# A change to a kernel

A Trainium2 kernel in raw Bass for eight cores. Each change is traced through the code before it is run; then its result is given, and at the end why.

## The inputs

From the reference program:

~~~python
kernel_name = 'mk_adaln_d1_jaxref_1024_43c8be'
def setup_inputs(seed: int = 0):
    np.random.seed(seed)
    _w = jnp.asarray
    def _L0_attn_setup():
        import jax, jax.numpy as jnp
        import numpy as np
        D_MODEL, N_HEADS, N_KV, HEAD_DIM, D_LAT = (1024, 8, 2, 128, 32)
        N_REP = N_HEADS // N_KV
        B, T = (2, 2048)
        key = jax.random.key(seed)
        ks = jax.random.split(key, 8)
        s = lambda fan_in: 1.0 / np.sqrt(fan_in)
        return {'x': jax.random.normal(ks[0], (B, T, D_MODEL), jnp.float32), 'wq': jax.random.normal(ks[1], (D_MODEL, N_HEADS * HEAD_DIM), jnp.float32) * s(D_MODEL), 'wk_down': jax.random.normal(ks[2], (D_MODEL, N_KV * D_LAT), jnp.float32) * s(D_MODEL), 'wv_down': jax.random.normal(ks[3], (D_MODEL, N_KV * D_LAT), jnp.float32) * s(D_MODEL), 'wk_up': jax.random.normal(ks[4], (D_LAT, HEAD_DIM), jnp.float32) * s(D_LAT), 'wv_up': jax.random.normal(ks[5], (D_LAT, HEAD_DIM), jnp.float32) * s(D_LAT), 'wo': jax.random.normal(ks[6], (N_HEADS * HEAD_DIM, D_MODEL), jnp.float32) * s(N_HEADS * HEAD_DIM)}
    _L0_attn_in = _L0_attn_setup()
    def _L0_ffn_setup():
        import jax, jax.numpy as jnp
        import numpy as np
        TOP_K = 2
        key = jax.random.key(seed)
        ks = jax.random.split(key, 8)
        B, T, D, H, E = (2, 2048, 1024, 512, 8)
        s = 1.0 / np.sqrt(D)
        return {'x': jax.random.normal(ks[0], (B, T, D), dtype=jnp.float32), 'W_g': jax.random.normal(ks[1], (D, E), dtype=jnp.float32) * s, 'W_gate': jax.random.normal(ks[2], (E, D, H), dtype=jnp.float32) * s, 'W_up': jax.random.normal(ks[3], (E, D, H), dtype=jnp.float32) * s, 'W_down': jax.random.normal(ks[4], (E, H, D), dtype=jnp.float32) * (1.0 / np.sqrt(H)), 'W_shared_gate': jax.random.normal(ks[5], (D, H), dtype=jnp.float32) * s, 'W_shared_up': jax.random.normal(ks[6], (D, H), dtype=jnp.float32) * s, 'W_shared_down': jax.random.normal(ks[7], (H, D), dtype=jnp.float32) * (1.0 / np.sqrt(H))}
    _L0_ffn_in = _L0_ffn_setup()
    _L0_c = _w((lambda *s: np.random.randn(*s).astype(np.float32) * 0.05)(8, 1024))
    _L0_wmod = _w((lambda *s: np.random.randn(*s).astype(np.float32) * 0.05)(1024, 6 * 1024) * (1024 ** -0.5))
    _d = {
        "L0_attn_x": _L0_attn_in["x"],
        "L0_attn_wq": _L0_attn_in["wq"],
        "L0_attn_wk_down": _L0_attn_in["wk_down"],
        "L0_attn_wv_down": _L0_attn_in["wv_down"],
        "L0_attn_wk_up": _L0_attn_in["wk_up"],
        "L0_attn_wv_up": _L0_attn_in["wv_up"],
        "L0_attn_wo": _L0_attn_in["wo"],
        "L0_ffn_W_g": _L0_ffn_in["W_g"],
        "L0_ffn_W_gate": _L0_ffn_in["W_gate"],
        "L0_ffn_W_up": _L0_ffn_in["W_up"],
        "L0_ffn_W_down": _L0_ffn_in["W_down"],
        "L0_ffn_W_shared_gate": _L0_ffn_in["W_shared_gate"],
        "L0_ffn_W_shared_up": _L0_ffn_in["W_shared_up"],
        "L0_ffn_W_shared_down": _L0_ffn_in["W_shared_down"],
        "L0_c": _L0_c,
        "L0_wmod": _L0_wmod,
    }
    _x0 = _d["L0_attn_x"]
    _d["L0_attn_x"] = jax.random.normal(jax.random.fold_in(jax.random.key(seed), 1), (8, 2048, 1024), dtype=_x0.dtype)
    del _x0
    return _d
~~~

## The kernel

This version passes the check below. Parts that the changes do not touch are left out, as marked.

~~~python
import numpy as np
import ml_dtypes
from contextlib import ExitStack
import concourse.bass as bass
import concourse.mybir as mybir
from concourse.bass_utils import run_bass_kernel_spmd
F32 = mybir.dt.float32
BF16 = mybir.dt.bfloat16
AX = mybir.AxisListType.X
ALU = mybir.AluOpType
ACT = mybir.ActivationFunctionType
T = 2048
D = 1024
# ... lines 14 to 16 left out
E = 8
NE = E + 1
HE = 512
# ... lines 20 to 23 left out
NXR = 8
NT = T // 128
NR = 39
# ... lines 27 to 33 left out
def unit_span(u):
    c, p, j = UNITS[u]
    lo = max(512 * c, 128 * j)
# ... lines 37 to 42 stand in the diff
def prep_turn(c):
    return [("tr", c, q) for q in range(4)]
def prep_project(c):
# ... lines 46 to 50 left out
def post(i):
    ahead = [("ldx", i + 2)] if i + 2 < NT else []
    return [ahead + [("out", i, 0), ("out", i, 1)], [("stat", i)], [("n", i)], [("xr", i)], [("rt", i)]]
# ... lines 54 to 61 left out
def spread(units, pieces):
    s, k = [], 0
    for n, u in enumerate(units):
        s.append(u)
# ... lines 66 to 69 left out
def weave(main, extra):
    s, k = [], 0
    for n, x in enumerate(main):
        s.append(x)
        is_open = x[0] == "pj" and x[3] < 3
        while k < len(extra) * (n + 1) // len(main) and not (is_open and extra[k][0] in ("mr", "wo")):
            s.append(extra[k])
            k += 1
# ... lines 78 to 85 stand in the diff
        s.append(("u", u))
        for back in (3,):
            v = u - back
            if v >= 0 and UNITS[v][2] == 4 * UNITS[v][0] + 3:
                s.append(("nz", UNITS[v][0], UNITS[v][1]))
    return s
def merge(units, pieces):
    heads = []
    for x in units:
        if x[0] == "u":
            heads.append([x])
        else:
            heads[-1].append(x)
# ... lines 99 to 105 left out
def merge_early(units, first, n, second):
    heads = []
    for x in units:
        if x[0] == "u":
            heads.append([x])
        else:
            heads[-1].append(x)
    cut = sum(len(h) for h in heads[:n])
    return merge(units[:cut], first) + merge(units[cut:], second)
SLOT = {t: t % 4 if t < 12 else t % 2 for t in range(NT)}
EARLIER = {t: [b for b in range(t) if SLOT[b] == SLOT[t]] for t in range(NT)}
USES = [sum(SLOT[t] == k for t in range(NT)) for k in range(4)]
def shared_tile(t):
    s = [("g", t)]
    if t:
        s.append(("at", t - 1))
    s.append(("u2", t))
    if t + 1 < NT:
        s.append(("xt", t + 1))
    if t:
        s.append(("dn", t - 1))
    if t + 3 < NT:
        s.append(("lh", t + 3))
    if 2 < t + 2 < 14:
        s.append(("ly", t + 2))
    if t in (13, 14):
        s.append(("ly", t + 1))
    return s
def routed_tile(t):
    s = [("g", t), ("at", t - 1), ("u2", t)]
    if t + 1 < NT + NR:
        s.append(("xt", t + 1))
    if t + 3 < NT + NR:
# ... lines 139 to 146 stand in the diff
    s += [("ma", 0, 0), ("wup", 0)] + [("ma", 0, k) for k in range(1, 8)] + [("mc", 0)]
    for dc in range(NDC + 1):
        if dc < NDC:
            s.append(("wqt", dc))
        if dc:
            s.append(("wqf", dc - 1))
    s += prep_rows(0) + [("ma", 1, k) for k in range(8)] + [("mc", 1)]
    sums = [[("ma", m, k) for k in range(8)] for m in range(6)]
    rows = [[("mr", m, 0), ("mr", m, 1)] for m in range(6)]
# ... lines 156 to 159 left out
    f = with_weights(f, [("lwo", h) for h in range(8)] + loads((15, 16, 17), UPP))
    s += merge_early(attention(0), f, 11, with_weights(rows[2] + fold, loads((16, 17), LOW)))
    f = weave(weave(prep_turn(2) + prep_project(2), sums[3] + rows[3]), prep_rows(3))
    f = with_weights(f, loads((18, 19), LOW) + loads((8, 9), LOW))
    s += merge_early(attention(1), f, 21, with_weights(sums[4] + rows[4], loads((10, 11), LOW)))
    f = weave(prep_turn(3) + prep_project(3), sums[5] + rows[5])
    f = with_weights(f, loads((12, 13, 14, 15), LOW) + loads((20, 21), LOW))
    f += [("ldx", 0), ("ldx", 1)] + with_weights(post_run(range(0, 3)), loads((22, 23), LOW) + loads((6, 14), UPP))
    s += merge(attention(2), f)
    f = with_weights(post_run(range(3, 12)), loads(range(8), LOW) + loads((0,), UPP))
# ... lines 170 to 172 left out
    f = weave(f, w) + loads((12, 13), UPP)
# ... lines 174 to 181 left out
    s.append(("xt", 0))
    early = loads((20, 21, 22, 4, 5), UPP)
    late = loads((7, 9, 10, 11, 18, 19, 8, 23, 1, 2, 3), UPP)
    for t in range(NT):
# ... lines 186 to 190 left out
            s += [("s_c", 0), ("s_d", 0)]
        if t == 7:
            s.append(("s_e", 0))
# ... lines 194 to 208 stand in the diff
    rings = ((0, 1, 2, 3, 4, 5, 6, 7), (6, 7), (2, 3))
    phase, n, at = 0, 0, {}
    for x in sched:
# ... lines 212 to 215 left out
        if x[0] in ("wup", "wqt", "wqf", "mc", "mr", "wo", "tr", "kn", "qn", "out", "xr", "rt") or (x[0] == "pj" and x[3] == 0):
            at[x] = rings[phase][n % len(rings[phase])]
            n += 1
            if x[0] == "pj":
                for k in range(1, 4):
                    at[x[:3] + (k,)] = at[x]
    return at
def build_program():
    nc = bass.Bass("TRN2", target_bir_lowering=False, dynamic_dma_scratch_size=8192)
# ... lines 225 to 232 left out
    dwgate = nc.dram_tensor("w_gate", [E, D, HE], F32, kind="ExternalInput")
    dwup = nc.dram_tensor("w_up", [E, D, HE], F32, kind="ExternalInput")
    dwdown = nc.dram_tensor("w_down", [E, HE, D], F32, kind="ExternalInput")
    dwsg = nc.dram_tensor("w_sg", [D, HE], F32, kind="ExternalInput")
    dwsu = nc.dram_tensor("w_su", [D, HE], F32, kind="ExternalInput")
    dwsd = nc.dram_tensor("w_sd", [HE, D], F32, kind="ExternalInput")
# ... lines 239 to 262 left out
    with ctx:
        def sb(name, shape, dt):
            return nc.alloc_sbuf_tensor(name, shape, dt)
        def sem(name):
            return ctx.enter_context(nc.semaphore(name))
# ... lines 268 to 282 stand in the diff
        wupT = high("wupT", [128, 2, 32], BF16, 3, 2560)
        k2 = high("k2", [128, 512], BF16, 3, 2688)
        wq_aug = [high("wq_aug%d" % h, [128, 4, 4, 128], BF16, 4 + h) for h in range(2)]
        xTr = [high("xTr%d" % k, [128, NDC, 128], BF16, 4, 2048 * k) for k in range(2)]
        h2o = high("h2o", [128, 2, D], BF16, 5)
# ... lines 288 to 296 left out
        sa_col = high("sa_col", [128, 8], F32, 9, 4000)
        ca_col = high("ca_col", [128, 8], F32, 9, 4032)
# ... lines 299 to 305 stand in the diff
        rsg = high("rsg", [128, 512], F32, 12, 2048)
# ... lines 307 to 313 stand in the diff
        lg = high("lg", [128, NT, E], F32, 23, 2048)
        wg_bf = high("wg_bf", [128, NDC, 8], BF16, 23, 2560)
        st_bn = high("st_bn", [128, 2, 2, 6], F32, 23, 2688)
        st_mv = high("st_mv", [128, NT, 2], F32, 23, 2784)
# ... lines 318 to 327 left out
        gbv = at("gbv", [128, D], BF16, 196608)
        identb = at("identb", [128, 128], BF16, 198656)
        iota = at("iota", [128, 128], BF16, 198912)
        tri = at("tri", [128, 128], BF16, 199168)
        onesb = at("onesb", [128, 128], BF16, 199424)
        lane_c = at("lane_c", [128, 6], F32, 199680)
        idx_g = at("idx_g", [128, NR], mybir.dt.int32, 199712)
        idx_s = at("idx_s", [128, 2, NR], mybir.dt.int32, 199168)
        w_slot = at("w_slot", [128, NR], F32, 200032)
        w_addr = at("w_addr", [128, NR], mybir.dt.int32, 200192)
        xg = at("xg", [128, 2, D], BF16, 200448)
        xT = [at("xT%d" % k, [128, NDC, 128], BF16, 204544 + 2048 * k) for k in range(2)]
        silu_s = at("silu_s", [128, HE], BF16, 208640)
        act_s = at("act_s", [128, HE], BF16, 209664)
        actT = at("actT", [128, 2, 4, 128], BF16, 210688)
        yb = at("yb", [128, 2, D], F32, 212736)
# ... lines 344 to 359 left out
        r_ex = high("r_ex", [128, 3, NR], F32, 8, 3168)
        nb = at("nb", [128, 4, D], BF16, 212736)
        pT = at("pT", [128, 4, 2, 512], BF16, 200448)
        h_rows = [xg[:, 0, :], xg[:, 1, :]] + [high("h_rows%d" % k, [128, D], BF16, 1, 2048 * (k - 2))[:, :] for k in (2, 3)]
        y_rows = [yb[:, 0, :], yb[:, 1, :]] + [high("y_rows%d" % k, [128, D], F32, k)[:, :] for k in (2, 3)]
        nln = at("nln", [8, 512], F32, 208640)
        bbf = at("bbf", [8, 512], BF16, 210688)
        rl = at("rl", [128, 512], F32, 208640)
        rr = at("rr", [128, 512], F32, 210688)
        sp = [ctx.enter_context(nc.psum_tensor("sp%d" % i, [128, 2, 512], F32)) for i in range(2)]
# ... lines 370 to 373 left out
        d_x = [sem("d_x%d" % k) for k in range(NXR)]
# ... lines 375 to 387 left out
        d_ws, d_w7 = sem("d_ws"), sem("d_w7")
        d_wm = [sem("d_w_" + m) for m in ("gate", "up", "down")]
# ... lines 390 to 392 left out
        p_proj, p_nrm = sem("p_proj"), sem("p_nrm")
        p_s, p_pv, p_out = sem("p_s"), sem("p_pv"), sem("p_out")
        p_xr, p_rt, p_rank, p_map = sem("p_xr"), sem("p_rt"), sem("p_rank"), sem("p_map")
        p_xt, p_g, p_u, p_at, p_dn = sem("p_xt"), sem("p_g"), sem("p_u"), sem("p_at"), sem("p_dn")
        v_self, v_init = sem("v_self"), sem("v_init")
        p_row, v_row = sem("p_row"), sem("v_row")
        v_macc, v_mod, v_wup, v_wo = sem("v_macc"), sem("v_mod"), sem("v_wup"), sem("v_wo")
# ... lines 400 to 425 left out
        with nc.Block() as block:
            @block.sync
            def _(sync):
                wmod_k = dwmod.ap().rearrange("(p k) n -> k p n", k=8)
                def load_mod(m):
                    for k in range(8):
                        if m:
                            sync.wait_ge(v_macc, 8 * (m - 1) + k + 1)
                        sync.dma_start(out=wm[:, k, 0:D], in_=wmod_k[k, :, D * MCOL[m]:D * (MCOL[m] + 1)]
                                       ).then_inc(d_mod[k], 16)
                def load_x1(i):
                    if i >= NXR:
                        sync.wait_ge(*n1_done(i - NXR))
                    sync.dma_start(out=xr[:, i % NXR, 0:D], in_=dx[128 * i:128 * (i + 1), :]).then_inc(d_x[i % NXR], 16)
# ... lines 440 to 458 left out
                def store_h2(i):
                    sync.wait_ge(v_h2, i + 1)
                    sync.dma_start(out=d_h2[128 * i:128 * (i + 1), :], in_=h2o[:, i % 2, :]).then_inc(d_h2w[i % 2], 16)
# ... lines 462 to 485 left out
                for item in SCHED:
                    kind, n = item[0], item[1]
# ... lines 488 to 508 left out
            def _(gpsimd):
# ... lines 510 to 513 left out
                for dc in range(NDC):
                    gpsimd.dma_start(out=wq_in[:, dc // 2, D * (dc % 2):D * (dc % 2 + 1)], in_=wq_k[dc]).then_inc(d_wq[dc], 16)
                def load_wo(h):
                    gpsimd.dma_start(out=wo_in[:, h // 2, D * (h % 2):D * (h % 2 + 1)],
                                     in_=dwo[128 * h:128 * (h + 1), :]).then_inc(d_wo[h // 4], 16)
                def factors(c):
                    gs = slice(4 * c, 4 * c + 4)
# ... lines 521 to 527 left out
                    gpsimd.tensor_tensor(st_l[:, gs, 3:4], st_l[:, gs, 0:1], st_l[:, gs, 2:3],
                                         ALU.mult).then_inc(g_rs1, 1)
                def rstd(i):
                    gpsimd.wait_ge(v_mv, i + 1)
                    gpsimd.tensor_tensor(st_mv[:, i, 1:2], st_mv[:, i, 1:2], lane_c[:, 3:4], ALU.pow).then_inc(g_rstd, 1)
                def normalise1(i):
                    if i < 4:
                        return
                    gpsimd.wait_ge(g_rs1, 2 * (i // 4) + 2)
# ... lines 537 to 552 stand in the diff
                        gpsimd.wait_ge(p_xt, 12)
                    elif k in (2, 3):
                        gpsimd.wait_ge(d_y[k], 16 * USES[k])
# ... lines 556 to 575 left out
                        gpsimd.wait_ge(p_mod, 2)
                    elif k in (20, 21):
                        gpsimd.wait_ge(d_x1[k - 18], 16 * (NT // NX))
# ... lines 579 to 604 stand in the diff
                    for q in range(4):
                        hot = r_map[q][:, :, 2, :]
                        for k in range(3):
                            part = r_hi[:, k, 8 * q:8 * q + 8, None].to_broadcast([128, 8, NR])
                            gpsimd.tensor_tensor(r_map[q][:, :, 3 + k, :], hot, part, ALU.mult).then_inc(g_part, 1)
                def gather(t):
# ... lines 611 to 616 left out
                    gpsimd.indirect_dma_start(xg[:, t % 2, :], None, d_h2[:, :],
                                              bass.IndirectOffsetOnAxis(ap=idx_g[:, r:r + 1], axis=0)
                                              ).then_inc(d_xg[t % 2], 16)
                dy_half = dy.ap().rearrange("t (h c) -> (t h) c", h=2)
                def add_routed(t):
# ... lines 622 to 625 left out
                    for dch in range(2):
                        cols = slice(512 * dch, 512 * (dch + 1))
# ... lines 628 to 630 left out
                        gpsimd.indirect_dma_start(dy_half[:, :], bass.IndirectOffsetOnAxis(ap=idx_s[:, dch, r:r + 1], axis=0),
                                                  yb[:, t % 2, cols], None, compute_op=ALU.add
                                                  ).then_inc(d_sc[dch], 16)
# ... lines 634 to 640 stand in the diff
                        scale_wsd(n)
                    elif kind == "rs":
                        factors(n)
# ... lines 644 to 654 left out
            def _(pe):
# ... lines 656 to 668 left out
                def wq_transpose(dc):
# ... lines 670 to 672 left out
                    for h in range(8):
                        t = pe.transpose(psb[b][:, 128 * h:128 * (h + 1)],
                                         wq_in[:, dc // 2, D * (dc % 2) + 128 * h:D * (dc % 2) + 128 * (h + 1)], identb[:])
# ... lines 676 to 688 left out
                def mod_columns(m):
                    pe.wait_ge(v_macc, 8 * (m + 1))
# ... lines 691 to 697 left out
                def mod_rows(m, dch):
                    pe.wait_ge(v_macc, 8 * (m + 1))
# ... lines 700 to 704 left out
                def wo_fold(grp, dch):
# ... lines 706 to 710 left out
                    for n, h in enumerate((2 * grp, 4 + 2 * grp, 2 * grp + 1, 5 + 2 * grp)):
                        t = pe.matmul(ps[b][32 * n:32 * n + 32, :], wupT[:, 1, :],
                                      wo_in[:, h // 2, D * (h % 2) + 512 * dch:D * (h % 2) + 512 * (dch + 1)],
# ... lines 714 to 728 left out
                def project(c, r, part):
# ... lines 730 to 746 left out
                    if part == 3:
                        t.then_inc(p_proj, 1)
# ... lines 749 to 765 left out
                def scores(u):
# ... lines 767 to 776 left out
                    for hh in range(2):
                        dst = sp[u % 2][:, hh, 0:w]
                        rows = slice(64 * hh, 64 * hh + 64)
                        t = pe.matmul(dst, k_aug[rows, 128 * j:128 * (j + 1)], q_aug[rows, c % 2, q0:q0 + w],
                                      start=True, stop=True)
                    if j >= 4 * c:
                        for hh in range(2):
                            t = pe.matmul(sp[u % 2][:, hh, 0:128], identb[:], masked[:], start=False, stop=True,
# ... lines 785 to 814 left out
                def router_transpose(i):
                    pe.wait_ge(v_h2, i + 1)
                    b = XB[("xr", i)]
# ... lines 818 to 824 stand in the diff
                    pe.wait_ge(v_xr, i + 1)
                    b = XB[("rt", i)]
# ... lines 827 to 832 left out
                def rank():
                    pe.wait_ge(v_top, 1)
                    claim(3)
                    cols = r_sx[:].rearrange("p a b -> p (a b)")
                    end = E * (NT + 1)
                    pe.matmul(ps[3][:, 0:end], onesb[:], cols[:, 0:end], start=True, stop=False)
                    for n in range(2, NT + 1):
                        pe.matmul(ps[3][:, E * n:end], onesb[:], cols[:, E:E + end - E * n],
                                  start=False, stop=False, skip_group_check=True)
                    t = pe.matmul(ps[3][:, 0:end], tri[:], cols[:, E:E + end], start=False, stop=True)
# ... lines 843 to 855 left out
                w_reg, w_place, w_twice = [None, None], [None, None], [None, None]
                def x_transpose(t):
                    if t < NT:
                        pe.wait_ge(d_hg[SLOT[t]], 16 * (len(EARLIER[t]) + 1))
                        rows = h_rows[SLOT[t]]
                    else:
                        pe.wait_ge(d_xg[t % 2], 16 * ((t - NT) // 2 + 1))
                        rows = xg[:, t % 2, :]
                    claim(4)
                    for dc in range(NDC):
                        m = pe.transpose(psb[4][:, 128 * dc:128 * (dc + 1)], rows[:, 128 * dc:128 * (dc + 1)], identb[:])
                    m.then_inc(p_xt, 1)
# ... lines 868 to 877 stand in the diff
                def load_place(t):
                    k = t % 2
                    if w_place[k] is not None:
                        pe.free_register(w_twice[k])
# ... lines 882 to 897 stand in the diff
                    claim(0)
                    for dc in range(NDC):
                        m = expert_mm(t, ps[0][:, :], xT[t % 2][:, dc, :], dc, dc == 0, dc == NDC - 1)
                    m.then_inc(p_g, 1)
# ... lines 902 to 908 stand in the diff
                    m.then_inc(p_u, 1)
                    freed[1] = (v_act, t + 1)
                def act_transpose(t):
                    pe.wait_ge(v_act, t + 1)
                    claim(5)
                    for hc in range(4):
                        m = pe.transpose(psb[5][:, 128 * hc:128 * (hc + 1)], act_s[:, 128 * hc:128 * (hc + 1)],
                                         identb[:])
                    m.then_inc(p_at, 1)
                    freed[5] = (a_aT, t + 1)
                def down(t):
                    pe.wait_ge(a_aT, t + 1)
# ... lines 921 to 927 stand in the diff
                            m = expert_mm(t, ps[6 + dch][:, :], actT[:, t % 2, hc, :],
                                          16 + 2 * hc + dch, hc == 0, hc == 3)
                        m.then_inc(p_dn, 1)
                        freed[6 + dch] = (v_y, 2 * t + dch + 1)
                for item in SCHED:
                    kind, n = item[0], item[1]
# ... lines 934 to 941 left out
                    elif kind == "mr":
                        mod_rows(n, item[2])
                    elif kind == "wo":
                        wo_fold(n, item[2])
                    elif kind == "tr":
                        norm_transpose(n, item[2])
                    elif kind == "pj":
                        project(n, item[2], item[3])
# ... lines 950 to 959 left out
                    elif kind == "out":
                        out(n, item[2])
                    elif kind == "xr":
# ... lines 963 to 975 left out
                    elif kind == "at":
# ... lines 977 to 980 left out
            def _(vec):
                done = [0]
                def then(inst):
                    done[0] += 1
                    inst.then_inc(v_self, 1)
                    vec.wait_ge(v_self, done[0])
                def mod_sum(m, k):
                    vec.wait_ge(d_mod[k], 16 * (m + 1))
                    if k == 0:
# ... lines 990 to 997 left out
                        t = vec.tensor_scalar(acc[m][:], wm[:, k, 0:D], c_si32[:, k:k + 1], None, ALU.mult)
                    else:
                        vec.wait_ge(v_macc, 8 * m + k)
                        t = vec.scalar_tensor_tensor(acc[m][:], wm[:, k, 0:D], c_si32[:, k:k + 1], acc[m][:],
                                                     ALU.mult, ALU.add)
                    t.then_inc(v_macc, 1)
# ... lines 1004 to 1015 left out
                def mod_rows(m, dch):
# ... lines 1017 to 1021 left out
                    cols = slice(512 * dch, 512 * (dch + 1))
                    row = ps[XB[("mr", m, dch)]]
                    if m in (2, 5):
# ... lines 1025 to 1029 left out
                        vec.scalar_tensor_tensor(gbv[:, cols], rsg[:, :], -1.0, rfac[:, :], ALU.add,
                                                 ALU.mult).then_inc(v_row, 1)
                    elif m == 3:
                        vec.tensor_scalar_add(ca1[:, cols], row, 1.0).then_inc(v_row, 1)
                    else:
                        vec.tensor_copy(sab[:, cols], row).then_inc(v_row, 1)
                def wo_fold(grp, dch):
                    vec.wait_ge(v_row, 2)
                    cols = slice(512 * dch, 512 * (dch + 1))
                    vec.wait_ge(p_wo, 2 * grp + dch + 1)
                    vec.tensor_tensor(wo_pk[:, grp, cols], ps[XB[("wo", grp, dch)]], gbv[:, cols], ALU.mult).then_inc(v_wo, 1)
                def stats(i):
                    vec.wait_ge(d_x[i % NXR], 16 * (i // NXR + 1))
# ... lines 1043 to 1049 left out
                def hT_copy(c, q):
# ... lines 1051 to 1055 left out
                    vec.tensor_scalar(hT_at(dc, 512 * c, 512), psb[XB[("tr", c, q)]][:, 512:1024], ca_col[:, dc:dc + 1],
                                      sa_col[:, dc:dc + 1], ALU.mult, ALU.add).then_inc(v_hT, 1)
                def q_slot(c, r):
                    return q_aug[:, c % 2, 512 * r:512 * (r + 1)]
                def project(c, r):
                    if r not in (1, 3, 5):
                        return
                    vec.wait_ge(p_proj, 6 * c + PRO[r])
# ... lines 1064 to 1071 left out
                def k_square(c):
# ... lines 1073 to 1076 left out
                    vec.tensor_tensor(k2[:], ks, ks, ALU.mult).then_inc(v_k2, 1)
                def q_square(c):
# ... lines 1079 to 1084 left out
                    qs = q_aug[:, c % 2, 0:T]
                    vec.tensor_tensor(q2[:].rearrange("p a b -> p (a b)"), qs, qs, ALU.mult).then_inc(v_q2, 1)
# ... lines 1087 to 1093 left out
                def divide(c, p):
# ... lines 1095 to 1098 left out
                    vec.tensor_tensor(z_sb[p // 2][ro:ro + 64, 512 * c:512 * (c + 1)], ps[4 + p % 2][0:64, :],
                                      rr[64:128, :], ALU.mult).then_inc(v_z, 1)
                def out(i, dch):
                    if dch == 0:
                        vec.wait_ge(d_xw[i % NX], 16 * (i // NX + 1))
                    cols = slice(512 * dch, 512 * (dch + 1))
                    vec.wait_ge(p_out, 2 * i + dch + 1)
                    vec.tensor_tensor(xw[i % NX][:, cols], xw[i % NX][:, cols], ps[XB[("out", i, dch)]],
                                      ALU.add).then_inc(v_x1, 1)
                def stat(i):
# ... lines 1109 to 1111 left out
                    then(vec.bn_aggr(st_mv[:, i, :], st_bn[:, i % 2, :, :].rearrange("p a b -> p (a b)")))
                    vec.tensor_scalar_add(st_mv[:, i, 1:2], st_mv[:, i, 1:2], EPS).then_inc(v_mv, 1)
                def normalise(i):
                    if i == 0:
                        vec.wait_ge(v_row, 6)
                        vec.wait_ge(p_nrm, 8)
                        vec.wait_ge(p_proj, 24)
# ... lines 1119 to 1121 left out
                    vec.scalar_tensor_tensor(lnt[:], xw[i % NX][:], st_mv[:, i, 0:1], ca1[:], ALU.subtract,
                                             ALU.mult).then_inc(v_ln, 1)
                    if i >= 2:
                        vec.wait_ge(d_h2w[i % 2], 16 * (i // 2))
# ... lines 1126 to 1132 stand in the diff
                    if i == 0:
                        vec.wait_ge(p_proj, 24)
                    if i >= 2:
                        vec.wait_ge(p_rt, i - 1)
                    vec.tensor_copy(xTr[i % 2][:].rearrange("p a b -> p (a b)"), psb[XB[("xr", i)]]).then_inc(v_xr, 1)
# ... lines 1138 to 1148 left out
                def top_two():
                    e8 = r_cnt[:, 3, :]
                    vec.memset(r_sx[:], 0.0)
                    then(vec.tensor_scalar_add(e8, iota[:, 0:E], -float(E)))
# ... lines 1153 to 1155 left out
                    then(vec.tensor_tensor(r_p[:], r_p[:], per_tile(r_m[:]), ALU.mult))
                    for k, sel in enumerate((r_s1, r_s2)):
                        then(vec.reduce_max(r_w[:, k, :], r_p[:], axis=AX))
                        then(vec.tensor_tensor(r_v[:], r_p[:], per_tile(r_w[:, k, :]), ALU.is_ge))
                        then(vec.tensor_tensor(r_v[:], r_v[:], e8[:, None, :].to_broadcast([128, NT, E]), ALU.mult))
                        then(vec.tensor_reduce(r_n[:], r_v[:], AX, ALU.min))
                        then(vec.tensor_tensor(sel[:], r_v[:], per_tile(r_n[:]), ALU.is_equal))
                        if k == 0:
                            then(vec.scalar_tensor_tensor(r_p[:], sel[:], -2.0, r_p[:], ALU.mult, ALU.add))
                    vec.tensor_tensor(r_sx[:, 1:NT + 1, :], r_s1[:], r_s2[:], ALU.add).then_inc(v_top, 1)
                def one_hots():
# ... lines 1167 to 1169 left out
                    tiles, first, last = r_cnt[:, 0, :], r_cnt[:, 1, :], r_cnt[:, 2, :]
# ... lines 1171 to 1183 left out
                    then(vec.tensor_tensor(r_lt[:], r_lt[:], tiles[:, None, :].to_broadcast([128, E, E]), ALU.mult))
                    then(vec.reduce_sum(first, r_lt[:], axis=AX))
                    then(vec.tensor_tensor(last, first, tiles, ALU.add))
                    then(vec.scalar_tensor_tensor(r_slot[:], first[:, None, :].to_broadcast([128, NT, E]), 128.0,
                                                  ps[3][:, 0:E * NT].rearrange("p (a b) -> p a b", b=E),
                                                  ALU.mult, ALU.add))
                    for k, sel in enumerate((r_s1, r_s2)):
                        then(vec.tensor_tensor(sel[:], sel[:], r_slot[:], ALU.mult))
# ... lines 1192 to 1203 left out
                    for q in range(4):
                        vec.tensor_tensor(r_map[q][:, :, 1, :], r_map[q][:, :, 2, :],
                                          iota[:, 8 * (q % 2):8 * (q % 2) + 8, None].to_broadcast([128, 8, NR]),
                                          ALU.mult)
# ... lines 1208 to 1212 left out
                def slot_tables():
                    last = r_cnt[:, 2, :]
                    vec.wait_ge(p_map, 1)
                    then(vec.tensor_copy(r_mp[:].rearrange("p a b -> p (a b)"), ps[2][:, 0:NV * NR]))
                    then(vec.scalar_tensor_tensor(r_tok[:], r_mp[:, 1, :], 128.0, r_mp[:, 0, :], ALU.mult, ALU.add))
                    vec.tensor_copy(idx_g[:], r_tok[:])
                    then(vec.tensor_scalar(r_pad[:], r_mp[:, 2, :], lane_c[:, 2:3], lane_c[:, 1:2],
                                           ALU.mult, ALU.add))
                    then(vec.tensor_tensor(r_pad[:], r_pad[:], r_tok[:], ALU.add))
                    vec.tensor_scalar_mul(idx_s[:, 0, :], r_pad[:], 2.0)
                    then(vec.tensor_scalar(idx_s[:, 1, :], r_pad[:], 2.0, 1.0, ALU.mult, ALU.add))
                    then(vec.tensor_tensor(r_pad[:], r_mp[:, 3, :], r_mp[:, 4, :], ALU.add))
                    vec.tensor_tensor(w_slot[:], r_pad[:], r_mp[:, 5, :], ALU.add)
# ... lines 1226 to 1235 stand in the diff
                    vec.wait_ge(a_silu, t + 1)
                    vec.wait_ge(p_u, t + 1)
                    if t:
                        vec.wait_ge(p_at, t)
                    vec.tensor_tensor(act_s[:], ps[1][:, :], silu_s[:], ALU.mult).then_inc(v_act, 1)
                def down(t):
# ... lines 1242 to 1247 left out
                    for dch in range(2):
                        cols = slice(512 * dch, 512 * (dch + 1))
                        if r > 1:
                            vec.wait_ge(d_sc[dch], 16 * (r - 1))
                        vec.wait_ge(p_dn, 2 * t + dch + 1)
                        if t < NT:
                            row = y_rows[SLOT[t]][:, cols]
                            vec.tensor_tensor(row, row, ps[6 + dch][:, :], ALU.add).then_inc(v_y, 1)
                        else:
                            vec.scalar_tensor_tensor(yb[:, t % 2, cols], ps[6 + dch][:, :], w_slot[:, r:r + 1],
                                                     gbv[:, cols], ALU.mult, ALU.mult).then_inc(v_y, 1)
# ... lines 1259 to 1267 left out
                for item in SCHED:
                    kind, n = item[0], item[1]
                    if kind == "ma":
                        mod_sum(n, item[2])
# ... lines 1272 to 1275 left out
                    elif kind == "mr":
                        mod_rows(n, item[2])
                    elif kind == "wo":
                        wo_fold(n, item[2])
                    elif kind == "st":
                        stats(n)
                    elif kind == "tr":
                        hT_copy(n, item[2])
                    elif kind == "pj" and item[3] == 3:
                        project(n, item[2])
# ... lines 1286 to 1291 left out
                    elif kind == "nz":
                        divide(n, item[2])
                    elif kind == "out":
                        out(n, item[2])
# ... lines 1296 to 1299 left out
                    elif kind == "xr":
# ... lines 1301 to 1316 left out
            def _(act):
# ... lines 1318 to 1321 left out
                act.dma_start(out=identb[:], in_=d_identb[:, :]).then_inc(d_id, 16)
# ... lines 1323 to 1353 left out
                def project(c, r):
                    if r not in (4, 0, 2):
                        return
                    act.wait_ge(p_proj, 6 * c + PRO[r])
# ... lines 1358 to 1408 left out
                def act_copy(t):
                    act.wait_ge(p_at, t + 1)
                    if t >= 2:
                        act.wait_ge(p_dn, 2 * (t - 1))
# ... lines 1413 to 1482 left out
~~~

## The check

Each version is built for the chip and then run in the instruction-level simulator with its race detector on. The run must end, and the outputs must be finite and agree with the reference within bounds. A version can fail by a data race, a semaphore race, a deadlock, NaN or inf, wrong values, a read of memory that it has not written, or a refusal by the build. The simulator fills memory that was never written with NaN and refuses most reads of bytes that still belong to an earlier tile.

## Change 1, to the kernel above

~~~diff
--- before.py
+++ after.py
@@ -37,6 +37,10 @@
     return lo, 512 * (c + 1) - lo
 def phys(e):
     return 0 if e == E else (e + 1) % 8
+SLOT_ELEMS = 3 * D * HE // 128
+def held(region):
+    s = region // 6
+    return (E if s == 0 else s - 1), region % 6
 def prep_rows(c):
     s = [("st", i) for i in range(4 * c, 4 * c + 4)] + [("rs", c)]
     return s + [("n1", i) for i in range(4 * c, 4 * c + 4)]
@@ -78,8 +82,9 @@
     return s + extra[k:]
 def with_weights(s, w):
     return spread(s, w) if w else s
-def loads(pages, experts):
-    return [("w", e, k) for k in pages for e in experts if not (e == E and k >= 16)]
+LOW, UPP = 0, 24
+def loads(pages, half):
+    return [("w", half + k) for k in pages if held(half + k) not in ((E, 4), (E, 5))]
 def attention(c):
     s = []
     for u in range(units_to(c), units_to(c + 1)):
@@ -139,8 +144,6 @@
         s.append(("gat", t + 3))
     s.append(("dn", t - 1))
     return s
-LOW = (8, 0, 1, 2)
-UPP = (3, 4, 5, 6)
 def schedule():
     s = [("ml", 0)] + [("lx", i) for i in range(4)] + [("ml", 1)] + [("lx", i) for i in range(4, 8)] + [("ml", 2)] + [("lx", i) for i in range(8, 12)]
     s += [("ml", 3)] + [("lx", i) for i in range(12, 16)] + [("ml", 4), ("ml", 5)]
@@ -194,15 +197,15 @@
         if t == 8:
             s.append(("s_f", 0))
         if t >= 8:
-            s += late[:7]
-            del late[:7]
+            s += late[:2]
+            del late[:2]
     s += [("gat", NT), ("gat", NT + 1), ("xt", NT), ("gat", NT + 2)]
-    last = [("w", 7, k) for k in range(24)]
+    last = [("w7", q) for q in range(6)]
     for t in range(NT, NT + NR):
         s += routed_tile(t)
-        if t > NT:
-            s += last[:2]
-            del last[:2]
+        if (t - NT) % 2:
+            s += last[:1]
+            del last[:1]
     s += [("at", NT + NR - 1), ("dn", NT + NR - 1)]
     return s
 def banks(sched):
@@ -268,15 +271,18 @@
         base, _top = nc.bump_sbuf(220800)
         def at(name, shape, dt, off):
             return nc.alloc_sbuf_tensor_at(name, shape, dt, offset=base + off)
-        w_k = [at("w_%d" % k, [128, 8, 512], BF16, 8192 * k) for k in range(24)]
+        w_k = [at("w_%d" % k, [128, 7 * SLOT_ELEMS + HE], BF16, 1024 * k) for k in range(24)]
+        w_r = [at("w_r%d" % r, [128, 4 * HE], BF16, 4096 * r) for r in range(48)]
+        def w_of(k, e):
+            return w_k[k][:, SLOT_ELEMS * phys(e):SLOT_ELEMS * phys(e) + HE]
         def low(name, shape, dt, page, off=0):
-            return at(name, shape, dt, 8192 * page + off)
+            return at(name, shape, dt, 4096 * (LOW + page) + off)
         def high(name, shape, dt, page, off=0):
-            return at(name, shape, dt, 8192 * page + 4096 + off)
-        wm = low("wm", [128, 8, 2 * D], F32, 0)
-        xr = low("xr", [128, NXR, 2 * D], F32, 8)
-        hT = low("hT", [128, 8, 4 * D], BF16, 16)
-        q_aug = high("q_aug", [128, 2, 4 * D], BF16, 0)
+            return at(name, shape, dt, 4096 * (UPP + page) + off)
+        wm = low("wm", [128, 8, D], F32, 0)
+        xr = low("xr", [128, NXR, D], F32, 8)
+        hT = low("hT", [128, 8, 2 * D], BF16, 16)
+        q_aug = high("q_aug", [128, 2, 2 * D], BF16, 0)
         k_aug = high("k_aug", [128, T], BF16, 2)
         va = high("va", [128, 16, 64], BF16, 3)
         ones32 = high("ones32", [128, 128], F32, 3, 2048)
@@ -299,7 +305,7 @@
         knm = high("knm", [8, 2, 4], F32, 9, 4064)
         wqT = high("wqT", [128, 2, 8, 128], BF16, 10)
         wo_pk = high("wo_pk", [128, 2, D], BF16, 10)
-        wq_in = high("wq_in", [128, 4, 4 * D], BF16, 11)
+        wq_in = high("wq_in", [128, 4, 2 * D], BF16, 11)
         q2 = high("q2", [128, 4, 512], BF16, 11)
         lnt = high("lnt", [128, D], F32, 11)
         wsd_in = [high("wsd_in%d" % k, [128, 512], F32, 12 + k) for k in range(2)]
@@ -307,7 +313,7 @@
         rfac = high("rfac", [128, 512], F32, 13, 2048)
         wk_in = high("wk_in", [128, NDC, 64], BF16, 16)
         wku_s = high("wku_s", [32, 2, 128], F32, 15)
-        wo_in = high("wo_in", [128, 4, 4 * D], BF16, 18)
+        wo_in = high("wo_in", [128, 4, 2 * D], BF16, 18)
         xw = [high("xw%d" % k, [128, D], F32, 18 + k) for k in range(NX)]
         ca1 = high("ca1", [128, D], F32, 22)
         sab = high("sab", [128, D], BF16, 23)
@@ -537,16 +543,29 @@
                     gpsimd.wait_ge(p_tr, 4 * (i // 4))
                     gpsimd.tensor_scalar(nb[:, i % 4, :], xr[:, i % NXR, 0:D], st_l[:, i, 2:3], st_l[:, i, 3:4],
                                          ALU.mult, ALU.add).then_inc(g_n1, 1)
-                def weights(e, k):
-                    if e in (8, 0, 1, 2):
+                def fetch(region, e, q):
+                    if q < 4:
+                        side, src = q // 2, (dwsg, dwsu)[q // 2] if e == E else (dwgate, dwup)[q // 2][e]
+                        rows = src.rearrange("(p k) n -> p k n", k=8)[:, 4 * (q % 2):4 * (q % 2) + 4, :]
+                        dst = w_r[region][:].rearrange("p (k n) -> p k n", k=4)
+                    else:
+                        side = 2
+                        rows = dwdown[e].rearrange("(c p) n -> p c n", p=128)[:, 2 * (q % 2):2 * (q % 2) + 2, :]
+                        dst = w_r[region][:].rearrange("p (c n) -> p c n", c=2)
+                    done = d_ws if e == E else d_w7 if e == 7 else d_wm[side]
+                    gpsimd.dma_start(out=dst, in_=rows).then_inc(done, 16)
+                def weights_last(q):
+                    gpsimd.wait_ge(p_dn, 2 * NT)
+                    fetch(q, 7, q)
+                def weights(region):
+                    k = region % 24
+                    if region < UPP:
                         if k < 8:
                             gpsimd.wait_ge(v_macc, 48)
                         elif k < 16:
                             gpsimd.wait_ge(*n1_done(k))
                         else:
                             gpsimd.wait_ge(p_proj, 6 * ((k - 16) // 2 + 1))
-                    elif e == 7:
-                        gpsimd.wait_ge(p_dn, 2 * NT)
                     elif k == 0:
                         gpsimd.wait_ge(p_s, units_to(3))
                     elif k == 1:
@@ -579,26 +598,14 @@
                         gpsimd.wait_ge(v_ln, NT)
                     elif k == 22:
                         gpsimd.wait_ge(v_ln, NT)
-                    rows = slice(128 * (k % 8), 128 * (k % 8 + 1))
-                    if k < 8:
-                        src, done = (dwsg if e == E else dwgate[e])[rows, :], d_wm[0]
-                    elif k < 16:
-                        src, done = (dwsu if e == E else dwup[e])[rows, :], d_wm[1]
-                    else:
-                        hc, dch = (k - 16) // 2, k % 2
-                        src, done = dwdown[e, 128 * hc:128 * (hc + 1), 512 * dch:512 * (dch + 1)], d_wm[2]
-                    if e == E:
-                        done = d_ws
-                    elif e == 7:
-                        done = d_w7
-                    gpsimd.dma_start(out=w_k[k][:, phys(e), :], in_=src).then_inc(done, 16)
+                    fetch(region, *held(region))
                 def scale_wsd(n):
                     if n == 0:
-                        gpsimd.wait_ge(p_proj, 24)
+                        gpsimd.wait_ge(v_macc, 48)
                         gpsimd.wait_ge(v_row, 8)
                     gpsimd.wait_ge(d_wsd[n % 2], 16 * (n // 2 + 1))
                     cols = slice(512 * (n % 2), 512 * (n % 2 + 1))
-                    gpsimd.tensor_tensor(w_k[16 + n][:, phys(E), :], wsd_in[n % 2][:], gbv[:, cols],
+                    gpsimd.tensor_tensor(w_of(16 + n, E), wsd_in[n % 2][:], gbv[:, cols],
                                          ALU.mult).then_inc(g_wsd, 1)
                 def weight_parts():
                     gpsimd.wait_ge(v_hot, 1)
@@ -634,7 +641,9 @@
                 for item in SCHED:
                     kind, n = item[0], item[1]
                     if kind == "w":
-                        weights(n, item[2])
+                        weights(n)
+                    elif kind == "w7":
+                        weights_last(n)
                     elif kind == "lwo":
                         load_wo(n)
                     elif kind == "wsd":
@@ -818,7 +827,7 @@
                     claim(b)
                     for dc in range(NDC):
                         m = pe.transpose(psb[b][:, 128 * dc:128 * (dc + 1)],
-                                         h2o[:, i % 2, :].rearrange("p (a k) -> p k a", k=8)[:, dc, :], identb[:])
+                                         h2o[:, i % 2, 128 * dc:128 * (dc + 1)], identb[:])
                     m.then_inc(p_xr, 1)
                     freed[b] = (v_xr, i + 1)
                 def router(i):
@@ -868,10 +877,10 @@
                     freed[4] = (a_xt, t + 1)
                 def expert_mm(t, dst, lhsT, k, start, stop):
                     if t < NT:
-                        return pe.matmul(dst, lhsT, w_k[k][:, phys(E), :], start=start, stop=stop)
+                        return pe.matmul(dst, lhsT, w_of(k, E), start=start, stop=stop)
                     place = w_place[t % 2]
-                    byte = pe.to_reg(place * 2 + (base + 8192 * k))
-                    m = pe.matmul(dst, lhsT, w_k[k][:].rearrange("p a b -> p (a b)")[:, bass.ds(place, 512)],
+                    byte = pe.to_reg(place * 2 + (base + 1024 * k))
+                    m = pe.matmul(dst, lhsT, w_k[k][:, bass.ds(place, HE)],
                                   start=start, stop=stop)
                     pe.free_register(byte)
                     return m
@@ -882,16 +891,16 @@
                         pe.free_register(w_reg[k])
                     w_reg[k] = pe.alloc_register("w_place%d" % t)
                     pe.reg_load(w_reg[k], w_addr[0:1, t - NT:t - NT + 1])
-                    w_place[k] = pe.snap(w_reg[k], donate=True, min_val=0, max_val=7 * 512)
+                    w_place[k] = pe.snap(w_reg[k], donate=True, min_val=0, max_val=7 * SLOT_ELEMS)
                     w_twice[k] = pe.to_reg(w_place[k] * 2)
                 def gate(t):
                     if t == 0:
-                        pe.wait_ge(d_ws, 256)
+                        pe.wait_ge(d_ws, 4 * 16)
                     if t == NT:
-                        pe.wait_ge(d_wm[0], 7 * 8 * 16)
+                        pe.wait_ge(d_wm[0], 7 * 2 * 16)
                         pe.wait_ge(v_tab, 1)
                     if t == NT + 16:
-                        pe.wait_ge(d_w7, 24 * 16)
+                        pe.wait_ge(d_w7, 6 * 16)
                     if t >= NT:
                         load_place(t)
                     pe.wait_ge(a_xt, t + 1)
@@ -902,7 +911,7 @@
                     freed[0] = (a_silu, t + 1)
                 def up(t):
                     if t == NT:
-                        pe.wait_ge(d_wm[1], 7 * 8 * 16)
+                        pe.wait_ge(d_wm[1], 7 * 2 * 16)
                     claim(1)
                     for dc in range(NDC):
                         m = expert_mm(t, ps[1][:, :], xT[t % 2][:, dc, :], 8 + dc, dc == 0, dc == NDC - 1)
@@ -921,7 +930,7 @@
                     if t == 0:
                         pe.wait_ge(g_wsd, 8)
                     if t == NT:
-                        pe.wait_ge(d_wm[2], 7 * 8 * 16)
+                        pe.wait_ge(d_wm[2], 7 * 2 * 16)
                     for dch in range(2):
                         claim(6 + dch)
                         for hc in range(4):
@@ -1126,7 +1135,9 @@
                         vec.wait_ge(p_xr, i - 1)
                     vec.wait_ge(v_ln, i + 1)
                     vec.wait_ge(g_rstd, i + 1)
-                    vec.scalar_tensor_tensor(h2o[:, i % 2, :], lnt[:], st_mv[:, i, 1:2], sab[:], ALU.mult,
+                    vec.scalar_tensor_tensor(h2o[:, i % 2, :].rearrange("p (k a) -> p k a", k=8),
+                                             lnt[:].rearrange("p (a k) -> p k a", k=8), st_mv[:, i, 1:2],
+                                             sab[:].rearrange("p (a k) -> p k a", k=8), ALU.mult,
                                              ALU.add).then_inc(v_h2, 1)
                 def router_copy(i):
                     vec.wait_ge(p_xr, i + 1)
@@ -1226,10 +1237,10 @@
                     then(vec.tensor_tensor(r_eg[:], last[:, None, :].to_broadcast([128, NR, E]),
                                            iota[:, 0:NR, None].to_broadcast([128, NR, E]), ALU.is_le))
                     then(vec.reduce_sum(r_ex[:, 0, :], r_eg[:], axis=AX))
-                    then(vec.tensor_scalar(r_ex[:, 1, :], r_ex[:, 0, :], float(E - 1), -float(8 * 512),
+                    then(vec.tensor_scalar(r_ex[:, 1, :], r_ex[:, 0, :], float(E - 1), -float(8 * SLOT_ELEMS),
                                            ALU.is_ge, ALU.mult))
                     then(vec.tensor_scalar(r_ex[:, 2, :], r_ex[:, 0, :], float(E - 1), 1.0, ALU.min, ALU.add))
-                    then(vec.scalar_tensor_tensor(r_ex[:, 0, :], r_ex[:, 2, :], 512.0, r_ex[:, 1, :],
+                    then(vec.scalar_tensor_tensor(r_ex[:, 0, :], r_ex[:, 2, :], float(SLOT_ELEMS), r_ex[:, 1, :],
                                                   ALU.mult, ALU.add))
                     vec.tensor_copy(w_addr[:], r_ex[:, 0, :]).then_inc(v_tab, 1)
                 def gated(t):
~~~

### Trace

**Step 1. The diff, hunk by hunk.**
- `SLOT_ELEMS`, `held`: a slot has 12288 elements; a region maps to (expert, sixth).
- `loads`: items become `("w", region)`; `LOW, UPP = 0, 24`.
- `late[:2]`, `last` of six `("w7", q)`: cadence of loads.
- Layout: `w_k` with a 1024-byte pitch, new alias `w_r` (48 regions of 4096 bytes), `low`/`high` at 4096-byte pages; `wm`, `xr`, `hT`, `q_aug`, `wq_in`, `wo_in` lose their gaps.
- `fetch`, `weights_last`, `weights`: bigger DMAs on `d_ws`, `d_w7`, `d_wm`.
- `scale_wsd`: `v_macc` 48 replaces `p_proj` 24; destination `w_of`.
- `router_transpose`, `normalise`: the feature permutation moves into `h2o`.
- `expert_mm`, `load_place`, `gate`, `up`, `down`, `r_ex`: new addresses and counts.

**Step 2. Do the new addresses agree between writer and reader?** `SLOT_ELEMS = 3*1024*512/128 = 12288`, or 24576 bytes, which is six regions. `w_of(k, e)` starts at byte `1024*k + 24576*phys(e)`. For region 6s+q, `w_r` starts at 24576s + 4096q, thus k = 4q to 4q+3. Region 0 holds gate k=0..3, region 1 gate 4..7, regions 2 and 3 up 8..15. For q=4 the source is `[:, 0:2, :]` of `p c n`, each c having 1024 columns; element (c, n) lands at 1024c+n, hence block 16+2c+dch. `down` reads `16 + 2 * hc + dch`. For q=5 the slice is 2:4, giving blocks 20..23. All agree.

`held`: s=0 is E, s=1 is expert 0, s=7 is expert 6. `phys` gives 0, 1 and 7. Expert 7 has `phys` 0, and `fetch(q, 7, q)` writes regions 0..5, as required.

**Step 3. Bounds.** `w_k` has 7*12288+512 = 86528 elements, 173056 bytes. For k=23: 23552+173056 = 196608, exactly where `gbv` begins. `w_r[47]` also ends at 196608. The register maximum 7*12288 plus `HE` reaches 86528, inside the tile. The largest address in the tables is 86016, and expert 7 gives 8*12288 - 98304 = 0. These integers are exact in fp32.

**Step 4. Is the contraction order still consistent?** Gate and up rows are now read as `"(p k) n -> p k n"`, so partition p of block dc holds feature 8p+dc. `h2o` is written as `"p (k a) -> p k a"` from `lnt` and `sab` viewed `"p (a k) -> p k a"`; column 128k+a holds feature 8a+k. Transposing columns 128dc..128dc+127 puts feature 8a+dc on partition a, matching the weights. The router formerly took the same features by a strided view, and its contiguous slice now gives the same rows. `d_h2` stores the permuted rows, and both `h_rows` and gathered `xg` pass through `x_transpose` in contiguous blocks. The down projection contracts over hidden units, and `w_down` keeps its `(c p)` order, so its outputs stay in natural order.

The vector operands have partition dim 0 and two free dims, with steps 1 and 8 on the reads; `normalise` keeps its waits on `v_ln` and `g_rstd`.

**Step 5. Do the compacted temporaries fit their pages?** `wm` is eight 4096-byte rows on low pages 0..7; `xr` uses 8..15. `hT` rows have 2048 bf16, pages 16..23. `q_aug` rows have T=2048 elements and `q_slot` ends within them. `wq_in` and `wo_in` index up to `D*(h%2)+1024` = 2048. `hT_at` itself is left out; the wait `6*((k-16)//2+1)` implies two pages per chunk, which fits.

**Step 6. Is every region loaded after its old owner?** A low region k is exactly low page k, and the waits stay keyed on k. The high regions are high pages 0..23 with the same branches. For y rows, regions 26 and 27 wait `d_y[k]` at `16*USES[k]`, which is 48 for both. `h_rows2` and `h_rows3` share region 25, which waits `p_xt` 12. Some high branches and some schedule fragments are left out.

Coverage: visible LOW lists name 16..23, 8..15 and 0..7; regions 4 and 5 are excluded for the scaled shared down. Visible UPP lists sum to all 24 pages. How `early` is consumed is left out.

**Step 7. Can `late` be cut short or block?** It has 11 items. At two per tile: t=8 takes 7 and 9; t=11 takes 8 and 23; t=12 takes 1 and 2; t=13 takes 3. Nothing is dropped. Region 26 at t=12 needs the store of tile 10, whose `dn` is in `shared_tile(11)`. Region 27 at t=13 needs tile 11, whose `dn` is in `shared_tile(12)`. Region 25 needs transposes 0..11, already scheduled. No producer lies behind its waiter.

**Step 8. `scale_wsd`.** Does dropping `p_proj` 24 expose a buffer? The old destination lay under `hT`; the new one, blocks 16..23 of slot 0, is bytes 16384..24575, low pages 4 and 5, hence `wm` rows 4 and 5. The vector engine reads those with `v_macc` increments, and the sixth sum brings 48. `gpsimd.wait_ge(v_macc, 48)` closes it. `gbv` still has `v_row` 8, `wsd_in` still has `d_wsd`. `down(0)` waits `g_wsd` 8.

**Step 9. Counts.** `d_ws` receives four DMAs, 64. Each `d_wm` receives seven experts times two, 224. `d_w7` receives six, 96. The waits take exactly the full totals, which the Trainium skill's page on DMA requires before data counts as landed.

**Step 10. Expert 7.** `last` gives one item after t=17, 19, ..., 27, so all six precede `gate(32)`. `weights_last` waits `p_dn` 32; the final shared `dn(15)` is in `routed_tile(16)`. Shared readers of slot 0 are therefore finished before the overwrite, including blocks 16..23.

**Step 11. Operand legality.** The fp32 to bf16 cast stays on GpSimd; the Trainium skill's DMA page ties casting to SWDGE. Partition is dim 0 on the SBUF side. In `side, src = q // 2, A if ... else B` the conditional binds inside the second element. One doubt is `dwsg.rearrange` directly on a DRAM tensor, where other lines write `.ap().rearrange`. The form `tensor.rearrange` is a described one, so no refusal is established.

**Step 12. Weighing.** No fault is found. The riskiest new access is the scaled shared down weight over `wm`, closed by `gpsimd.wait_ge(v_macc, 48)`. Residual doubt rests on the `rearrange` call and the unseen consumption of `early`. The forecast is a pass.

Verdict before the run: it passes the check (chance of passing: 77 in 100).

### Result

The version read memory that it had not written, or went out of bounds.

~~~text
RuntimeError: Attempt to read data for sbuf tensor w_0_43 (id: 6) accessed memory that's potentially conflicting with
  - w_r0_67 (line 273, 
~~~

## Trying a fix

The message refuses a read through w_0, which is w_k[0], of bytes that w_r0, allocated on line 273, wrote. The change allocates two sets of tensors over the same bytes: fetch writes region 0 through w_r[0], and gate(0) then reads w_of(0, E), bytes 0 to 1023, through w_k[0]. Equal addresses do not make w_k their owner, and step 2 compared addresses only. All other regions have this slip, in the routed reads of expert_mm too. The scaled blocks 16 to 23 are written through w_k, but expert 7 later overwrites them through w_r. The repair has to give every write and read one tensor. Separate w_k tensors would split each merged DMA into one per block, so one tensor of 8 * SLOT_ELEMS elements is used throughout, with k moved into its static slice.

~~~diff
--- before.py
+++ after.py
@@ -272,8 +272,7 @@
         def at(name, shape, dt, off):
             return nc.alloc_sbuf_tensor_at(name, shape, dt, offset=base + off)
-        w_k = [at("w_%d" % k, [128, 7 * SLOT_ELEMS + HE], BF16, 1024 * k) for k in range(24)]
-        w_r = [at("w_r%d" % r, [128, 4 * HE], BF16, 4096 * r) for r in range(48)]
+        w_all = at("w_all", [128, 8 * SLOT_ELEMS], BF16, 0)
         def w_of(k, e):
-            return w_k[k][:, SLOT_ELEMS * phys(e):SLOT_ELEMS * phys(e) + HE]
+            return w_all[:, SLOT_ELEMS * phys(e) + HE * k:SLOT_ELEMS * phys(e) + HE * (k + 1)]
         def low(name, shape, dt, page, off=0):
             return at(name, shape, dt, 4096 * (LOW + page) + off)
@@ -545,12 +544,13 @@
                                          ALU.mult, ALU.add).then_inc(g_n1, 1)
                 def fetch(region, e, q):
+                    held_bytes = w_all[:, 4 * HE * region:4 * HE * (region + 1)]
                     if q < 4:
                         side, src = q // 2, (dwsg, dwsu)[q // 2] if e == E else (dwgate, dwup)[q // 2][e]
                         rows = src.rearrange("(p k) n -> p k n", k=8)[:, 4 * (q % 2):4 * (q % 2) + 4, :]
-                        dst = w_r[region][:].rearrange("p (k n) -> p k n", k=4)
+                        dst = held_bytes.rearrange("p (k n) -> p k n", k=4)
                     else:
                         side = 2
                         rows = dwdown[e].rearrange("(c p) n -> p c n", p=128)[:, 2 * (q % 2):2 * (q % 2) + 2, :]
-                        dst = w_r[region][:].rearrange("p (c n) -> p c n", c=2)
+                        dst = held_bytes.rearrange("p (c n) -> p c n", c=2)
                     done = d_ws if e == E else d_w7 if e == 7 else d_wm[side]
                     gpsimd.dma_start(out=dst, in_=rows).then_inc(done, 16)
@@ -881,5 +881,5 @@
                     place = w_place[t % 2]
                     byte = pe.to_reg(place * 2 + (base + 1024 * k))
-                    m = pe.matmul(dst, lhsT, w_k[k][:, bass.ds(place, HE)],
+                    m = pe.matmul(dst, lhsT, w_all[:, HE * k:HE * k + 7 * SLOT_ELEMS + HE][:, bass.ds(place, HE)],
                                   start=start, stop=stop)
                     pe.free_register(byte)
~~~

Every weight write and read now names w_all, so no second tensor owns its bytes. The total is 98304 elements, 196608 bytes, ending where gbv begins; for k = 23 the slice ends at 11776 + 86528 = 98304. DMA counts and waits stay. The main risk is the routed address: its constant now comes partly from the slice, and byte must still match the register that the lowering wants, or registers may run out. Later hidden races are a smaller risk. Chance of passing: 66 in 100.

The patched version was refused by the build.

~~~text
ValueError: min() arg is an empty sequence
  line 663, in build_program: @block.tensor
  line 982, in _: gate(n)
  line 909, in gate: m = expert_mm(t, ps[0][:, :], xT[t % 2][:, dc, :], dc, dc == 0, dc == NDC - 1)
  line 882, in expert_mm: byte = pe.to_reg(place * 2 + (base + 1024 * k))
~~~

### A second try, on top of the first

The first fault is not reached again: the build now stops earlier, so the first patch fell short. The min() over an empty sequence at line 882 most likely means that no tensor-engine register was free. Previously byte equalled the address of w_k[k] at place, and freeing it returned the register. The patch moved k from the tensor's base into a slice offset, so the routed matmul likely formed another register expression, which was never freed. At 24 matmuls per tile the registers run out. The repair tried here restores w_k[k] as the routed operand and makes it the writer too: experts 0 to 7 get one DMA per block. Shared reads are static, so they and their four merged DMAs can both use w_r. Block counts become 7 * 8 * 16 and 24 * 16.

~~~diff
--- before.py
+++ after.py
@@ -272,7 +272,10 @@
         def at(name, shape, dt, off):
             return nc.alloc_sbuf_tensor_at(name, shape, dt, offset=base + off)
-        w_all = at("w_all", [128, 8 * SLOT_ELEMS], BF16, 0)
+        w_k = [at("w_%d" % k, [128, 7 * SLOT_ELEMS + HE], BF16, 1024 * k) for k in range(24)]
+        w_r = [at("w_r%d" % r, [128, 4 * HE], BF16, 4096 * r) for r in range(6)]
         def w_of(k, e):
-            return w_all[:, SLOT_ELEMS * phys(e) + HE * k:SLOT_ELEMS * phys(e) + HE * (k + 1)]
+            if e == E:
+                return w_r[k // 4][:, HE * (k % 4):HE * (k % 4) + HE]
+            return w_k[k][:, SLOT_ELEMS * phys(e):SLOT_ELEMS * phys(e) + HE]
         def low(name, shape, dt, page, off=0):
             return at(name, shape, dt, 4096 * (LOW + page) + off)
@@ -544,15 +547,18 @@
                                          ALU.mult, ALU.add).then_inc(g_n1, 1)
                 def fetch(region, e, q):
-                    held_bytes = w_all[:, 4 * HE * region:4 * HE * (region + 1)]
                     if q < 4:
                         side, src = q // 2, (dwsg, dwsu)[q // 2] if e == E else (dwgate, dwup)[q // 2][e]
                         rows = src.rearrange("(p k) n -> p k n", k=8)[:, 4 * (q % 2):4 * (q % 2) + 4, :]
-                        dst = held_bytes.rearrange("p (k n) -> p k n", k=4)
                     else:
                         side = 2
                         rows = dwdown[e].rearrange("(c p) n -> p c n", p=128)[:, 2 * (q % 2):2 * (q % 2) + 2, :]
-                        dst = held_bytes.rearrange("p (c n) -> p c n", c=2)
                     done = d_ws if e == E else d_w7 if e == 7 else d_wm[side]
-                    gpsimd.dma_start(out=dst, in_=rows).then_inc(done, 16)
+                    if e == E:
+                        dst = w_r[region][:].rearrange("p (k n) -> p k n", k=4)
+                        gpsimd.dma_start(out=dst, in_=rows).then_inc(done, 16)
+                        return
+                    for j in range(4):
+                        part = rows[:, j, :] if q < 4 else rows[:, j // 2, HE * (j % 2):HE * (j % 2) + HE]
+                        gpsimd.dma_start(out=w_of(4 * q + j, e), in_=part).then_inc(done, 16)
                 def weights_last(q):
                     gpsimd.wait_ge(p_dn, 2 * NT)
@@ -881,5 +887,5 @@
                     place = w_place[t % 2]
                     byte = pe.to_reg(place * 2 + (base + 1024 * k))
-                    m = pe.matmul(dst, lhsT, w_all[:, HE * k:HE * k + 7 * SLOT_ELEMS + HE][:, bass.ds(place, HE)],
+                    m = pe.matmul(dst, lhsT, w_k[k][:, bass.ds(place, HE)],
                                   start=start, stop=stop)
                     pe.free_register(byte)
@@ -898,8 +904,8 @@
                         pe.wait_ge(d_ws, 4 * 16)
                     if t == NT:
-                        pe.wait_ge(d_wm[0], 7 * 2 * 16)
+                        pe.wait_ge(d_wm[0], 7 * 8 * 16)
                         pe.wait_ge(v_tab, 1)
                     if t == NT + 16:
-                        pe.wait_ge(d_w7, 6 * 16)
+                        pe.wait_ge(d_w7, 24 * 16)
                     if t >= NT:
                         load_place(t)
@@ -912,5 +918,5 @@
                 def up(t):
                     if t == NT:
-                        pe.wait_ge(d_wm[1], 7 * 2 * 16)
+                        pe.wait_ge(d_wm[1], 7 * 8 * 16)
                     claim(1)
                     for dc in range(NDC):
@@ -931,5 +937,5 @@
                         pe.wait_ge(g_wsd, 8)
                     if t == NT:
-                        pe.wait_ge(d_wm[2], 7 * 2 * 16)
+                        pe.wait_ge(d_wm[2], 7 * 8 * 16)
                     for dch in range(2):
                         claim(6 + dch)
~~~

The routed operand and byte again match the form that built, and each block is written and read through one tensor. Shared blocks use w_r throughout; expert 7 overwrites slot 0 through w_k only after the wait on p_dn 32. Each d_wm receives 56 DMAs, d_w7 24 and d_ws still 4. The new risks are the integer-indexed source views and a check that treats overlapping w_k tensors as conflicting even on disjoint bytes; hidden order faults also remain possible. Chance of passing: 75 in 100.

The patched version passed the check.

The pass confirms that matching tensor names quiet the refusal and that the printed `byte` form builds; the register explanation stays likely, since the lowering is not printed. Only the check's bookkeeping is met, because the weights keep their addresses and order, and the patched version was not run on a chip. It gives up the merged loads of experts 0 to 7: 192 DMAs replace 48. The four shared ones stay merged.

## Why change 1 failed

The rule is the check's: the simulator "refuses most reads of bytes that still belong to an earlier tile". Before the change, `out=w_k[k][:, phys(e), :]` and the matmul used one name, which protected these reads. By the code, a chip would have read the same bytes after `pe.wait_ge(d_ws, 4 * 16)`, so the first fault is one of ownership, not of data.

The first patch most likely met a second limit, that of registers: one that is taken for an address stays in use until it is given back. `pe.free_register(byte)` does that only for the register that `byte` names. If the address built for the matmul's operand is another expression, a register taken for it stays in use. The form `w_k[k][:, bass.ds(place, HE)]` had built with this `byte` line, and the patched version, which returns to it, builds again. That fits the reading, but no run shows the lowering itself.

The trace in hindsight. Step 2 is true in what it states but stopped short; the false conclusions are Step 12's "No fault is found" and its forecast of a pass. Byte agreement was taken as enough, and no step asked under which name the bytes were written. The `at` helper allocates a separate tensor for each name, which was printed.

Step 3 counted both tensors' ends and stopped there. Step 9 closed the arrival of the data, which is a different matter from its ownership. Step 12 chose `scale_wsd` as the riskiest access, yet that write goes through `w_of`, the name that `down` reads for shared tiles.

The recounted bytes, totals and load cadence of steps 2, 3, 7, 9 and 10 hold for the version that they trace. The doubt about `dwsg.rearrange` is settled: every build passed it or failed later, in the tensor engine's block, and the patched version keeps the call.

The first try's forecast named the register risk and still gave 66 in 100. Keeping the routed operand's printed form would have avoided that risk.

To carry over. When a change gives the same SBUF bytes a second allocated name, check for each read that the last writer used the name being read; equal addresses and a completed semaphore wait do not satisfy this simulator. When an operand's offset form changes, check that the registers freed beside it are still the ones it uses.
